# A change to a kernel

A Trainium2 kernel in raw Bass. Each change is traced through the code before it is run; then its result is given, and at the end why.

## The inputs

From the reference program:

~~~python
kernel_name = 'mk_decoder_preln_d1_seqx_r8_b1c0e4'
~~~

The reference program's inputs, by name, type and shape:

~~~text
x: float32 [16, 128, 256]
ctx_2048: float32 [16, 128, 256]
L0_attn_W_qkv: float32 [256, 768]
L0_attn_b_qkv: float32 [768]
L0_attn_W_out: float32 [256, 256]
L0_attn_b_out: float32 [256]
L0_xattn_Wh: float32 [2, 128, 128]
L0_xattn_wg_w: float32 [256, 256]
L0_xattn_wo_w: float32 [256, 256]
L0_xattn_gn_gamma: float32 [256]
L0_xattn_gn_beta: float32 [256]
L0_ffn_W_up: float32 [256, 256]
L0_ffn_W_down: float32 [256, 256]
L0_ffn_W_gate: float32 [8, 256]
L0_ffn_W_expert: float32 [256, 256]
~~~

## The kernel

This version passes the check below. Parts that the changes do not touch are left out, as marked.

~~~python
from contextlib import ExitStack
import concourse.bass as bass
from concourse import mybir
ALU = mybir.AluOpType
ACT = mybir.ActivationFunctionType
F32 = mybir.dt.float32
F32R = mybir.dt.float32r
BF16 = mybir.dt.bfloat16
AX_X = mybir.AxisListType.X
P = 128
LN_EPS = 1e-5
GN_EPS = 1e-3
WINDOW = 64
HEADS = 16
DH = 16
ATT_SCALE = float(DH) ** -0.5
def kernel_body(nc, x, ctx_in, first_in, w_qkv, const_in, weights_in, mask_in, out):
    B, S, D = x.shape
    KT = D // P
    TPC = 2
    NC = B // TPC
    TOK = TPC * P
# ... lines 23 to 26 left out
    W2 = KT * D
    E = weights_in.shape[1] // KT - 6 * D
    W_EX = KT * (D + E)
    STEPS = NC - 2
    PART = (3 * W2 + W_EX) // STEPS
    assert S == P and D == 2 * P and NW == 2 and PART * STEPS == 3 * W2 + W_EX
    with ExitStack() as ctx:
        def sb(name, shape, dt=F32):
            return ctx.enter_context(nc.sbuf_tensor(name, shape, dt))
        def pb(name):
            return ctx.enter_context(nc.psum_tensor(name, [P, 512], F32))
        def sem(name):
# ... lines 39 to 41 left out
        x_all = sb("x_all", [P, NC, TPC * D])
        v_all = sb("v_all", [P, NC, KT, TOK])
# ... lines 44 to 48 left out
        w_raw = sb("w_raw", [P, 2 * W2 + STEPS * PART])
# ... lines 50 to 53 left out
        mask_sb = sb("mask_sb", [P, P + WINDOW], BF16)
        zeros = sb("zeros", [P, 2 * P], BF16)
        minus_half, minus_one, ln_eps, gn_eps = (
# ... lines 57 to 66 left out
        rsum = sb("rsum", [P, TPC, HEADS])
        att = sb("att", [P, TPC, D])
        attT = pair("attT", [P, KT, TOK])
        x1n = sb("x1n", [P, TPC, D])
# ... lines 71 to 83 stand in the diff
        on = sb("on", [P, TPC, D])
        yT = sb("yT", [P, KT, TOK])
        z_full = sb("z_full", [P, KT, TOK])
        zT = pair("zT", [P, KT, TOK])
        x2n = sb("x2n", [P, TPC, D])
        x2nT = pair("x2nT", [P, KT, TOK])
        uT = pair("uT", [P, KT, TOK])
        moe = sb("moe", [P, TPC, D])
# ... lines 92 to 104 left out
        def part_of(packed, first, width):
            return tuple(p.rearrange("p a b -> p (a b)")[:, first:first + KT * width]
                         .rearrange("p (k n) -> p k n", k=KT) for p in (packed[0][:, :, :], packed[1][:, :, :]))
        wout = tuple(p[:, 0] for p in wag)
        wg = tuple(p[:, 1] for p in wag)
        wo = part_of(later, 0, D)
        wup = part_of(later, W2, D)
        wdn = part_of(later, 2 * W2, D)
        wex = part_of(later, 3 * W2, D + E)
        s_bank = [pb("s_bank0"), pb("s_bank1")]
        t_bank = [pb("t_bank0"), pb("t_bank1")]
# ... lines 116 to 123 stand in the diff
        gram_ps, gram_sb_done, gram_hi, gram_lo = map(sem, "gram_ps gram_sb_done gram_hi gram_lo".split())
        hT_ps, k_ps, q_ps, v_ps, attT_ps, y_ps = map(sem, "hT_ps k_ps q_ps v_ps attT_ps y_ps".split())
        x1nT_ps, w_ps, qp_ps, vx_ps, sc_ps = map(sem, "x1nT_ps w_ps qp_ps vx_ps sc_ps".split())
        s_ps, pT_ps, pv_ps = map(sem, "s_ps pT_ps pv_ps".split())
        k_sb, q_sb, v_sb, x1_sb, w_sb, qp_sb, vx_sb = map(sem, "k_sb q_sb v_sb x1_sb w_sb qp_sb vx_sb".split())
        hT_hi, hT_lo, attT_hi, attT_lo, x1nT_hi, x1nT_lo = map(
            sem, "hT_hi hT_lo attT_hi attT_lo x1nT_hi x1nT_lo".split())
        max_sb, sub_sb, exp_sb, pT_sb, rsum_sb, att_sb = map(sem, "max_sb sub_sb exp_sb pT_sb rsum_sb att_sb".split())
        kh_dma = sem("kh_dma")
# ... lines 133 to 139 stand in the diff
        x2nT_hi, x2nT_lo, uT_hi, uT_lo = map(sem, "x2nT_hi x2nT_lo uT_hi uT_lo".split())
        top_sb, ld_sb, es_sb, ed_sb, ei_sb, rw_sb, moe_sb, acc_sb, out_sb = map(
            sem, "top_sb ld_sb es_sb ed_sb ei_sb rw_sb moe_sb acc_sb out_sb".split())
        st_out = sem("st_out")
        out_dram = out.rearrange("(c t) s d -> s c t d", t=TPC)
        x_dram = x.rearrange("(c t) s d -> s c t d", t=TPC)
        def tiles(ap):
            return ap.rearrange("p (t d) -> p t d", t=TPC)
        def halves(bank, n=512):
            return bank[:, 0:n].rearrange("p (k n) -> p k n", k=KT)
        UNITS = TPC * KT
        NK = HPH
        VX_BANKS = [g_bank[0], t_bank[1], g_bank[0], t_bank[1], g_bank[0], g_bank[0], s_bank[1], g_bank[1]]
        WAKE = 26
        DVE_BLOCKS, ACT_BLOCKS, POOL_BLOCKS = range(0, 5), range(5, 7), range(7, 8)
        EX_BANKS = (s_bank[1], g_bank[0])
        block = ctx.enter_context(nc.Block())
        @block.sync
# ... lines 158 to 168 stand in the diff
                for h in range(HPH):
                    rows = slice(DH * h, DH * h + DH)
# ... lines 171 to 176 stand in the diff
                sp.dma_start(ctxT[:, :, :], ctx_in[c]).then_inc(ld_ctx, 16)
            with sp.Fori(0, NC) as c:
                sp.wait_ge(out_sb, c + 1)
                sp.dma_start(out_dram[:, c], tiles(x_all[:, c, :])).then_inc(st_out, 16)
            sp.wait_ge(st_out, 16 * NC)
        @block.gpsimd
        def _(pool):
            pool.memset(zeros[:, :], 0.0).then_inc(zeros_set, 1)
            pool.memset(minus_half[:, :], -0.5)
            pool.memset(minus_one[:, :], -1.0)
            pool.memset(ln_eps[:, :], LN_EPS)
            pool.memset(gn_eps[:, :], GN_EPS).then_inc(small_set, 1)
            pool.wait_ge(small_set, 1)
            def rsqrt(c, mv, ve, rs, ag, pe, ps, eps):
                pool.wait_ge(ag, TPC * (c + 1))
                pool.tensor_tensor(ve[:, :], mv[:, :, 1], eps[:, :], ALU.add).then_inc(pe, 1)
                pool.wait_ge(pe, c + 1)
                pool.tensor_tensor(rs[:, :], ve[:, :], minus_half[:, :], ALU.pow).then_inc(ps, 1)
            def norm1(c):
                rsqrt(c, mv1, ve1, rs1, ag1, pe1, ps1, ln_eps)
            def add_bias(c):
                pool.wait_ge(hn_sb, TPC * (c + 1))
                for t in range(TPC):
# ... lines 200 to 205 stand in the diff
                pool.tensor_tensor(later[1][:, s, :], raw, later[0][:, s, :].bitcast(F32),
                                   ALU.subtract).then_inc(later_lo, 1)
            norm1(0)
            pool.memset(v_pairs[:, :, :, :, :, :], 0.0).then_inc(pool_const, 1)
            pool.wait_ge(pool_const, 1)
            for h in range(2):
                rows = slice(WINDOW * h, WINDOW * h + WINDOW)
                pool.memset(v_pairs[rows, :, :, :, h, DH:VW], 1.0).then_inc(pool_const, 1)
                pool.wait_ge(pool_const, 2 + h)
            pool.wait_ge(ld_first, 16)
            pool.wait_ge(k_sb, 1)
            for h in POOL_BLOCKS:
                pool.tensor_tensor(k_heads[:, :, h, :], kT[:, :, :],
# ... lines 219 to 225 stand in the diff
                pool.wait_ge(wag_hi, m + 1)
                pool.tensor_tensor(wag[1][:, m], raw, wag[0][:, m].bitcast(F32), ALU.subtract).then_inc(wag_lo, 1)
            split_wag(0)
            split_wag(1)
            pool.wait_ge(ld_const, 16)
            add_bias(0)
            add_bias(1)
            def attention(i, first, more):
                if more:
# ... lines 235 to 237 left out
                if first:
# ... lines 239 to 241 left out
                    pool.tensor_tensor(gram[1][:, :, :], gram_sb[:, :, :], gram[0][:, :, :].bitcast(F32),
                                       ALU.subtract).then_inc(gram_lo, 1)
                rsqrt(i, mv2, ve2, rs2, ag2, pe2, ps2, ln_eps)
            attention(0, True, True)
            with pool.Fori(1, NC - 2) as i:
# ... lines 247 to 274 stand in the diff
                                   ALU.add).then_inc(acc_sb, 1)
# ... lines 276 to 295 stand in the diff
            add_moe(NC - 1)
        @block.scalar
        def _(act):
            act.dma_start(first_sb[:, :], first_in).then_inc(ld_first, 16)
            act.dma_start(const_sb[:, :], const_in).then_inc(ld_const, 16)
            def copy_out(c, filled, bank, dst, done):
                act.wait_ge(filled, c + 1)
                act.activation(dst, halves(bank), ACT.Copy).then_inc(done, 1)
            def hT_out(c):
                copy_out(c, hT_ps, g_bank[0], hT[0][:, :, :], hT_hi)
            def k_out(c, bank):
                act.wait_ge(k_ps, c + 1)
                for k in range(KT):
                    last = act.activation(kT[:, k, :], halves(bank)[:, k, :], ACT.Identity,
                                          bias=bqk_sb[:, KT + k:KT + k + 1])
                last.then_inc(k_sb, 1)
            def q_out(c, bank):
                act.wait_ge(q_ps, c + 1)
                for k in range(KT):
                    last = act.activation(qT[:, k, :], halves(bank)[:, k, :], ACT.Identity,
                                          bias=bqk_sb[:, k:k + 1])
                last.then_inc(q_sb, 1)
            def exps(i, u):
                act.wait_ge(sub_sb, UNITS * i + u + 1)
                p = probs[u % 2]
                act.activation(p[:, :, :], p[:, :, :], ACT.Exp, scale=ATT_SCALE).then_inc(exp_sb, 1)
            def probsT_out(i, u):
                act.wait_ge(pT_ps, UNITS * i + u + 1)
                act.activation(probsT[u % 2][:, :], t_bank[u % 2][:, :], ACT.Copy).then_inc(pT_sb, 1)
            def gate_out(c, bank):
                act.wait_ge(w_ps, c + 1)
                act.activation(wT_all[:, :, c, :], halves(bank), ACT.Relu).then_inc(w_sb, 1)
            def attention(i, first, last):
# ... lines 329 to 334 left out
                if not last:
                    k_out(i + 1, g_bank[1])
                probsT_out(i, 1)
                exps(i, 3)
                if not last:
                    act.wait_ge(s_ps, UNITS * (i + 1))
                    q_out(i + 1, g_bank[0])
                probsT_out(i, 2)
                if not first:
                    copy_out(i - 1, x1nT_ps, g_bank[1], x1nT[0][:, :, :], x1nT_hi)
                probsT_out(i, 3)
# ... lines 346 to 358 stand in the diff
                act.activation(wqkv[0][:, :, m * D:(m + 1) * D], wqkv_raw[:, :, m * D:(m + 1) * D],
                               ACT.Copy).then_inc(wqkv_hi, 1)
                if m == 1:
                    hT_out(0)
            k_out(0, g_bank[1])
            act.wait_ge(k_sb, 1)
            for h in ACT_BLOCKS:
                act.activation(k_heads[:, :, h, :], kT[:, :, :], ACT.Copy,
                               scale=head_rows[:, h:h + 1]).then_inc(first_keys, 1)
            q_out(0, g_bank[0])
# ... lines 369 to 379 left out
            copy_out(NC - 1, qp_ps, s_bank[1], qpT[:, :, :], qp_sb)
            values_out(4)
            gate_out(NC - 1, s_bank[0])
            for c in range(5, NC):
                values_out(c)
            def y_out(c):
                act.wait_ge(yT_ps, c + 1)
                if type(c) is not int or c > 0:
                    act.wait_ge(z_sb, KT * c)
# ... lines 389 to 396 stand in the diff
                for t in range(TPC):
                    act.activation(on[:, t, :], bank[:, t * D:(t + 1) * D], ACT.Identity,
                                   scale=rs[:, t:t + 1], bias=shift[:, t:t + 1]).then_inc(on_sb, 1)
            def z_hi(c):
                if type(c) is not int or c > 0:
                    act.wait_ge(z_ps, c)
                act.wait_ge(z_sb, KT * (c + 1))
                act.activation(zT[0][:, :, :], z_full[:, :, :], ACT.Copy).then_inc(zT_hi, 1)
            def x2nT_out(c):
                copy_out(c, x2nT_ps, t_bank[1], x2nT[0][:, :, :], x2nT_hi)
# ... lines 407 to 412 left out
            def moe_out(c):
                act.wait_ge(rw_sb, c + 1)
                for t, bank in enumerate(EX_BANKS):
                    act.activation(moe[:, t, :], bank[:, 0:D], ACT.Copy, scale=rw[:, t:t + 1]).then_inc(moe_sb, 1)
            on_out(0, o_bank)
            on_out(1, t_bank[1], 1)
            y_out(0)
# ... lines 420 to 445 stand in the diff
        @block.vector
        def _(dve):
            def norm_stats(c, src, bn, mv, ag, source=None):
                dve.wait_ge(ld_x0, 16)
                if source is not None:
                    dve.wait_ge(source, c + 1)
                for t in range(TPC):
                    dve.bn_stats(bn[:, t, :], src(t))
                dve.drain()
                for t in range(TPC):
                    dve.bn_aggr(mv[:, t, :], bn[:, t, :]).then_inc(ag, 1)
            def normalize(c, src, dst, mv, rs, ps, done):
                dve.wait_ge(ps, c + 1)
                for t in range(TPC):
                    dve.tensor_scalar(dst[:, t, :], src(t), mv[:, t, 0:1], rs[:, t:t + 1],
                                      ALU.subtract, ALU.mult).then_inc(done, 1)
            def x_tile(c):
                return lambda t: x_all[:, c, t * D:(t + 1) * D]
            def lo_out(c, hi_done, bank, parts, done):
                dve.wait_ge(hi_done, c + 1)
                dve.tensor_tensor(parts[1][:, :, :], halves(bank), parts[0][:, :, :].bitcast(F32),
                                  ALU.subtract).then_inc(done, 1)
            def soften(i, u, started):
                bank = s_bank[u % 2][:, :].rearrange("p (h k) -> p h k", h=HPH)
                dve.wait_ge(s_ps, UNITS * i + u + 1)
                dve.tensor_reduce(rowmax[:, u % 2, :], bank, AX_X, ALU.max).then_inc(max_sb, 1)
                dve.wait_ge(max_sb, UNITS * i + u + 1)
                if started or u >= 2:
                    dve.wait_ge(pT_ps, UNITS * i + u - 1)
                dve.tensor_tensor(probs[u % 2][:, :, :], bank,
                                  rowmax[:, u % 2, :].unsqueeze(2).broadcast_to([P, HPH, WINDOW]),
                                  ALU.subtract).then_inc(sub_sb, 1)
            def v_out(c, bank):
                dve.wait_ge(v_ps, c + 1)
                if type(c) is not int or c > 0:
                    dve.wait_ge(pv_ps, UNITS * c)
                src = bank[:, :].rearrange("p (t j h d) -> p t j h d", t=TPC, h=2, d=DH)
                bias = bv_sb.rearrange("p (j h d) -> p j h d", h=2, d=DH)
                for w in range(NW):
                    for h in range(2):
                        wr = slice(WINDOW * w, WINDOW * w + WINDOW)
                        hr = slice(WINDOW * h, WINDOW * h + WINDOW)
                        last = dve.tensor_tensor(
                            v_pairs[hr, :, w, :, h, 0:DH], src[wr, :, :, h, :],
                            bias[wr, :, h, :].unsqueeze(1).broadcast_to([WINDOW, TPC, PAIRS, DH]), ALU.add)
                last.then_inc(v_sb, 1)
            def att_out(i, t):
                o = o_bank[:, 0:HEADS * VW].rearrange("p (h v) -> p h v", v=VW)
                dve.wait_ge(pv_ps, UNITS * i + KT * (t + 1))
                dve.reciprocal(rsum[:, t, :], o[:, :, DH]).then_inc(rsum_sb, 1)
                dve.wait_ge(rsum_sb, TPC * i + t + 1)
                dve.tensor_tensor(att[:, t, :].rearrange("p (h d) -> p h d", d=DH), o[:, :, 0:DH],
                                  rsum[:, t, :].unsqueeze(2).broadcast_to([P, HEADS, DH]),
                                  ALU.mult).then_inc(att_sb, 1)
            def norm1_stats(c):
                norm_stats(c, x_tile(c), bn1, mv1, ag1)
            def norm1(c):
                normalize(c, x_tile(c), hn, mv1, rs1, ps1, hn_sb)
            def norm2(c):
                normalize(c, x_tile(c), x1n, mv2, rs2, ps2, x1n_sb)
            def norm2_stats(c):
                norm_stats(c, x_tile(c), bn2, mv2, ag2, x1_sb)
            def attention(i, first, more, last):
                soften(i, 0, not first)
# ... lines 510 to 516 stand in the diff
                if not first:
                    norm2(i - 1)
# ... lines 519 to 524 stand in the diff
                if not last:
                    v_out(i + 1, g_bank[0])
                lo_out(i, attT_hi, s_bank[1], attT, attT_lo)
                if more:
# ... lines 529 to 531 left out
                dve.tensor_tensor(x_all[:, i, :], (s_bank[0] if last else g_bank[1])[:, :], x_all[:, i, :],
                                  ALU.add).then_inc(x1_sb, 1)
            norm1_stats(0)
            norm1(0)
            dve.wait_ge(ld_wqkv, 16)
            for n, m in enumerate((1, 0, 2)):
                dve.wait_ge(wqkv_hi, n + 1)
                at = slice(m * D, (m + 1) * D)
                dve.tensor_tensor(wqkv[1][:, :, at], wqkv_raw[:, :, at], wqkv[0][:, :, at].bitcast(F32),
# ... lines 541 to 557 stand in the diff
            attention(NC - 2, False, False, False)
            attention(NC - 1, False, False, True)
            norm2_stats(NC - 1)
            norm2(NC - 1)
            lo_out(NC - 1, x1nT_hi, t_bank[0], x1nT, x1nT_lo)
            dve.wait_ge(sc_ps, NC)
            dve.tensor_tensor(dec[:, :], c_bank[:, 0:KT * P], decay, ALU.mult).then_inc(dec_sb, 1)
            dve.wait_ge(dec_sb, 1)
            dve.scalar_tensor_tensor(out=dabs[:, :], in0=dec[:, :], scalar=-1.0, in1=dec[:, :],
                                     op0=ALU.mult, op1=ALU.max).then_inc(abs_sb, 1)
            dve.wait_ge(abs_sb, 1)
# ... lines 569 to 582 stand in the diff
                                         in1=uT[0][:, :, :].bitcast(F32), op0=ALU.max,
                                         op1=ALU.subtract).then_inc(uT_lo, 1)
            def route(c):
                dve.wait_ge(ld_x0, 16)
                dve.wait_ge(ex_ps, c + 1)
                for t, bank in enumerate(EX_BANKS):
                    dve.max(top[:, t, :], bank[:, D:D + E]).then_inc(top_sb, 1)
                dve.wait_ge(top_sb, TPC * (c + 1))
                dve.tensor_tensor(ldiff[:, :], top[:, :, 1], top[:, :, 0], ALU.subtract).then_inc(ld_sb, 1)
            def weigh(c):
                dve.wait_ge(es_sb, c + 1)
                dve.tensor_scalar(eden[:, :], esec[:, :], 1.0, None, ALU.add).then_inc(ed_sb, 1)
                dve.wait_ge(ed_sb, c + 1)
                dve.reciprocal(einv[:, :], eden[:, :]).then_inc(ei_sb, 1)
                dve.wait_ge(ei_sb, c + 1)
                for t in range(TPC):
                    last = dve.scalar_tensor_tensor(out=rw[:, t:t + 1], in0=esec[:, t:t + 1], scalar=einv[:, t:t + 1],
                                                    in1=einv[:, t:t + 1], op0=ALU.mult, op1=ALU.add)
                last.then_inc(rw_sb, 1)
            def finish(c):
# ... lines 603 to 642 stand in the diff
            def turn(bank, src, done):
                for k in range(KT):
                    for t in range(TPC):
# ... lines 646 to 653 stand in the diff
                        pe.matmul(dst, w[0][:, k, at], srcT[0][:, k, :], start=(k == 0), stop=False)
                        pe.matmul(dst, w[1][:, k, at], srcT[0][:, k, :], start=False, stop=False)
                    if lo is not None and f == 0:
# ... lines 657 to 663 stand in the diff
                    pe.matmul(bank, srcT[0][:, k, rows], w[0][:, k, col:col + width], start=(k == 0), stop=False)
                    pe.matmul(bank, srcT[0][:, k, rows], w[1][:, k, col:col + width], start=False, stop=False)
                if lo is not None:
                    pe.wait_ge(*lo)
                for k in range(KT):
                    last = pe.matmul(bank, srcT[1][:, k, rows], w[0][:, k, col:col + width],
                                     start=False, stop=(k == KT - 1))
                return last
            def tokens(bank, srcT, w, col, done, lo=None):
                for t in range(TPC):
                    last = rows_by(bank[:, t * D:(t + 1) * D], srcT, w, t, D, col, lo if t == 0 else None)
                last.then_inc(done, 1)
            def scores(i, u, started):
                t, k = divmod(u, KT)
                bank = s_bank[u % 2]
                if started or u >= 2:
                    pe.wait_ge(sub_sb, UNITS * i + u - 1)
# ... lines 681 to 694 left out
            def turn_probs(i, u, started):
                pe.wait_ge(exp_sb, UNITS * i + u + 1)
                if started or u >= 2:
                    pe.wait_ge(pT_sb, UNITS * i + u - 1)
# ... lines 699 to 702 left out
            def values(i, u, started):
                t, k = divmod(u, KT)
                pe.wait_ge(pT_sb, UNITS * i + u + 1)
# ... lines 706 to 709 left out
                for j in range(HPH // 2):
                    pair = k * HPH // 2 + j
                    for w in range(NW):
                        last = pe.matmul(
                            o_bank[WINDOW * w:WINDOW * (w + 1), pair * 2 * VW:(pair + 1) * 2 * VW],
                            probsT[u % 2][:, j * P + WINDOW * w:j * P + WINDOW * (w + 1)],
                            v_pairs[:, t, w, pair, :, :].rearrange("p h v -> p (h v)"), start=True, stop=True)
                last.then_inc(pv_ps, 1)
# ... lines 718 to 725 stand in the diff
                    pe.matmul(dst, gram[0][:, h, :], x1nT[0][:, h, :], start=True, stop=False)
                    pe.matmul(dst, gram[1][:, h, :], x1nT[0][:, h, :], start=False, stop=False)
                    last = pe.matmul(dst, gram[0][:, h, :], x1nT[1][:, h, :], start=False, stop=True)
                last.then_inc(qp_ps, 1)
            def cross_scores(c, src, loaded):
                pe.wait_ge(qp_sb, c + 1)
                if loaded is not None:
                    pe.wait_ge(loaded, 16 * (c + 1))
                for t in range(TPC):
                    for h in range(KT):
                        last = pe.matmul(c_bank[:, h * P:(h + 1) * P], src[:, h, t * P:(t + 1) * P],
                                         qpT[:, h, t * P:(t + 1) * P], start=False, stop=True,
                                         skip_group_check=True)
                last.then_inc(sc_ps, 1)
            def cross_values(c):
                if VX_BANKS[c] in VX_BANKS[:c]:
                    pe.wait_ge(vx_sb, max(b for b in range(c) if VX_BANKS[b] is VX_BANKS[c]) + 1)
# ... lines 743 to 747 left out
            def attention(i, first, last):
# ... lines 749 to 781 left out
                if not last:
                    pe.wait_ge(q_sb, i + 2)
                    tokens(g_bank[0], hT, wqkv, 2 * D, v_ps)
                values(i, 2, started)
# ... lines 786 to 796 stand in the diff
                    for h in range(KT):
                        mm = pe.matmul(g_bank[1][:, h * P:(h + 1) * P], whT_sb[:, h, :], whT_sb[:, h, :],
                                       start=True, stop=True)
                    mm.then_inc(gram_ps, 1)
                pe.wait_ge(att_sb, TPC * (i + 1))
                pe.wait_ge(sub_sb, UNITS * (i + 1))
                turn(s_bank[1], att, attT_ps)
                if first:
                    pe.wait_ge(wag_lo, 1)
# ... lines 806 to 817 stand in the diff
            for _ in range(WAKE):
                pe.matmul(c_bank[:, 0:KT * P], zeros[:, 0:P], zeros[:, 0:KT * P], start=True, stop=True,
                          skip_group_check=True)
            pe.wait_ge(ld_first, 16)
            pe.wait_ge(hn_sb, TPC)
            turn(g_bank[0], hn, hT_ps)
# ... lines 824 to 826 left out
            features(g_bank[1], wqkv, D, hT, k_ps, (hT_lo, 1))
# ... lines 828 to 832 left out
            pe.wait_ge(pool_const, 3)
            pe.wait_ge(ld_mask, 16)
# ... lines 835 to 841 left out
            pe.wait_ge(ld_ctx_all, 16)
# ... lines 843 to 846 left out
            turn(t_bank[0], x1n, x1nT_ps)
# ... lines 848 to 851 left out
            cross_queries(NC - 1, s_bank[1])
            cross_values(4)
            cross_scores(NC - 1, v_all[:, NC - 1], None)
# ... lines 855 to 862 stand in the diff
                mm.then_inc(o_ps, 1)
            def norm_turn(c):
                pe.wait_ge(on_sb, TPC * (c + 1))
                if type(c) is not int or c > 0:
                    pe.wait_ge(yT_sb, KT * c)
                turn(t_bank[0], on, yT_ps)
            def second(j, head, tail, turns, more):
                if head:
                    pe.wait_ge(x2n_sb, TPC * j)
                    if type(j) is not int or j > 1:
                        pe.wait_ge(x2nT_lo, j - 1)
                    turn(t_bank[1], x2n, x2nT_ps)
                if tail:
                    pe.wait_ge(zT_hi, j + 1)
                    if type(j) is not int or j > 0:
                        pe.wait_ge(x2_sb, j)
                    tokens(g_bank[1], zT, wo, 0, z_ps, (zT_lo, j + 1))
                if head:
                    pe.wait_ge(x2nT_hi, j)
                    if type(j) is not int or j > 1:
                        pe.wait_ge(uT_lo, j - 1)
                    features(s_bank[0], wup, 0, x2nT, up_ps, (x2nT_lo, j))
                if turns:
                    norm_turn(j + 1)
                if head:
                    if type(j) is not int or j > 1:
                        pe.wait_ge(moe_sb, TPC * (j - 1))
                    else:
                        pe.wait_ge(x2_sb, 2)
                    for t, bank in enumerate(EX_BANKS):
                        mm = rows_by(bank[:, 0:D + E], x2nT, wex, t, D + E, 0)
                    mm.then_inc(ex_ps, 1)
                if more:
                    cross_out(j + 2)
                if head:
                    pe.wait_ge(uT_hi, j)
                    if type(j) is not int or j > 1:
                        pe.wait_ge(out_sb, j - 1)
                    tokens(c_bank, uT, wdn, 0, dn_ps, (uT_lo, j))
            pe.wait_ge(aT_sb, 1)
            pe.wait_ge(later_lo, STEPS)
            pe.wait_ge(vx_sb, 4)
            cross_out(0)
            cross_out(1, t_bank[1])
            cross_values(5)
            cross_values(6)
# ... lines 909 to 915 stand in the diff
            tokens(g_bank[1], zT, wo, 0, z_ps, (zT_lo, 1))
# ... lines 917 to 922 stand in the diff
                second(j, True, True, True, True)
            second(NC - 2, True, True, True, False)
            second(NC - 1, True, True, False, False)
            second(NC, True, False, False, False)
# ... lines 927 to 981 left out
~~~

## The check

Each version is built for the chip and then run in the instruction-level simulator with its race detector on. The run must end, and the outputs must be finite and agree with the reference within bounds. A version can fail by a data race, a semaphore race, a deadlock, NaN or inf, wrong values, a read of memory that it has not written, or a refusal by the build. The simulator fills memory that was never written with NaN and refuses most reads of bytes that still belong to an earlier tile.

## Change 1, to the kernel above

~~~diff
--- before.py
+++ after.py
@@ -71,13 +71,15 @@
         x1nT = pair("x1nT", [P, KT, TOK])
         qpT = sb("qpT", [P, KT, TOK])
         ctxT = sb("ctxT", [P, KT, TOK])
-        bn1, bn2, bn4 = (sb(f"bn{n}", [P, TPC, 6]) for n in (1, 2, 4))
-        mv1, mv2, mv4 = (sb(f"mv{n}", [P, TPC, 2]) for n in (1, 2, 4))
-        rs1, rs2, rs4 = (sb(f"rs{n}", [P, TPC]) for n in (1, 2, 4))
-        ve1, ve2, ve4 = (sb(f"ve{n}", [P, TPC]) for n in (1, 2, 4))
-        norm_of_o = [tuple(sb(f"{n}{m}", [P, TPC, w] if w else [P, TPC]) for n, w in
-                           (("bno", 6), ("mvo", 2), ("veo", 0), ("rso", 0), ("neg_mean", 0), ("shift", 0)))
-                     for m in range(2)]
+        bn1, bn2 = (sb(f"bn{n}", [P, TPC, 6]) for n in (1, 2))
+        mv1, mv2 = (sb(f"mv{n}", [P, TPC, 2]) for n in (1, 2))
+        rs1, rs2 = (sb(f"rs{n}", [P, TPC]) for n in (1, 2))
+        ve1, ve2 = (sb(f"ve{n}", [P, TPC]) for n in (1, 2))
+        def norm_set(m):
+            return tuple(sb(f"{n}{m}", [P, TPC, w] if w else [P, TPC]) for n, w in
+                         (("bn", 6), ("mv", 2), ("ve", 0), ("rs", 0), ("neg_mean", 0), ("shift", 0)))
+        norm_o = norm_set("_o0"), norm_set("_o1")
+        norm_x2 = norm_set("_x2")
         dec = sb("dec", [P, KT * P])
         dabs = sb("dabs", [P, KT * P])
         aT = sb("aT", [P, KT, P])
@@ -116,8 +118,8 @@
         o_bank = pb("o_bank")
         g_bank = [pb("g_bank0"), pb("g_bank1")]
         c_bank = pb("c_bank")
-        ld_x0, ld_x, ld_ctx, ld_ctx_all, ld_first, ld_wqkv, ld_mask, ld_const, ld_w = map(
-            sem, "ld_x0 ld_x ld_ctx ld_ctx_all ld_first ld_wqkv ld_mask ld_const ld_w".split())
+        ld_x0, ld_x1, ld_x, ld_ctx, ld_ctx_all, ld_first, ld_wqkv, ld_mask, ld_const, ld_wag, ld_w = map(
+            sem, "ld_x0 ld_x1 ld_x ld_ctx ld_ctx_all ld_first ld_wqkv ld_mask ld_const ld_wag ld_w".split())
         zeros_set, small_set, pool_const, first_keys = map(sem, "zeros_set small_set pool_const first_keys".split())
         wqkv_hi, wqkv_lo, wag_hi, wag_lo, later_hi, later_lo = map(
             sem, "wqkv_hi wqkv_lo wag_hi wag_lo later_hi later_lo".split())
@@ -133,7 +135,7 @@
         ag1, pe1, ps1, hn_sb, xb_sb = map(sem, "ag1 pe1 ps1 hn_sb xb_sb".split())
         ag2, pe2, ps2, x1n_sb = map(sem, "ag2 pe2 ps2 x1n_sb".split())
         ag3, nm3, pe3, ps3, sh3, on_sb = map(sem, "ag3 nm3 pe3 ps3 sh3 on_sb".split())
-        ag4, pe4, ps4, x2n_sb = map(sem, "ag4 pe4 ps4 x2n_sb".split())
+        ag4, nm4, pe4, ps4, sh4, x2n_sb = map(sem, "ag4 nm4 pe4 ps4 sh4 x2n_sb".split())
         dec_sb, abs_sb, aT_sb = map(sem, "dec_sb abs_sb aT_sb".split())
         o_ps, yT_ps, z_ps, x2nT_ps, up_ps, ex_ps, dn_ps = map(sem, "o_ps yT_ps z_ps x2nT_ps up_ps ex_ps dn_ps".split())
         yT_sb, z_sb, zT_hi, zT_lo, x2_sb = map(sem, "yT_sb z_sb zT_hi zT_lo x2_sb".split())
@@ -158,11 +160,11 @@
         def _(sp):
             sp.dma_start(tiles(x_all[:, 0, :]), x_dram[:, 0]).then_inc(ld_x0, 16)
             sp.dma_start(wqkv_raw[:, :, :], w_qkv.rearrange("(k p) n -> p k n", p=P)).then_inc(ld_wqkv, 16)
+            sp.dma_start(tiles(x_all[:, 1, :]), x_dram[:, 1]).then_inc(ld_x1, 16)
             sp.dma_start(mask_sb[:, :], mask_in).then_inc(ld_mask, 16)
-            sp.dma_start(x_all[:, 1:NC, :].rearrange("p c (t d) -> p c t d", t=TPC), x_dram[:, 1:NC]).then_inc(ld_x, 16)
-            sp.dma_start(w_raw[:, :], weights_in[:, 0:w_raw.shape[1]]).then_inc(ld_w, 16)
+            sp.dma_start(w_raw[:, 0:2 * W2], weights_in[:, 0:2 * W2]).then_inc(ld_wag, 16)
+            sp.dma_start(x_all[:, 2:NC, :].rearrange("p c (t d) -> p c t d", t=TPC), x_dram[:, 2:NC]).then_inc(ld_x, 16)
             sp.dma_start(ctxT[:, :, :], ctx_in[0]).then_inc(ld_ctx, 16)
-            sp.dma_start(v_all[:, :, :, :], ctx_in.rearrange("c p k n -> p c k n")).then_inc(ld_ctx_all, 16)
             def spread_keys(c):
                 sp.wait_ge(k_sb, c + 1)
                 sp.wait_ge(s_ps, UNITS * c)
@@ -171,6 +173,8 @@
                     sp.dma_start(k_heads[rows, :, h, :], kT[rows, :, :]).then_inc(kh_dma, 16)
             sp.wait_ge(first_keys, HPH)
             spread_keys(1)
+            sp.dma_start(w_raw[:, 2 * W2:], weights_in[:, 2 * W2:]).then_inc(ld_w, 16)
+            sp.dma_start(v_all[:, :, :, :], ctx_in.rearrange("c p k n -> p c k n")).then_inc(ld_ctx_all, 16)
             with sp.Fori(1, NC - 1) as c:
                 spread_keys(c + 1)
                 sp.wait_ge(sc_ps, c)
@@ -200,6 +204,7 @@
                     xt = x_all[:, c, t * D:(t + 1) * D]
                     pool.tensor_tensor(xt, xt, bout_sb, ALU.add).then_inc(xb_sb, 1)
             def split_later(s):
+                pool.wait_ge(ld_w, 16)
                 raw = w_raw[:, 2 * W2:].rearrange("p (a b) -> p a b", b=PART)[:, s, :]
                 pool.tensor_copy(later[0][:, s, :], raw).then_inc(later_hi, 1)
                 pool.wait_ge(later_hi, s + 1)
@@ -219,7 +224,7 @@
                                    head_rows[:, h:h + 1].unsqueeze(2).broadcast_to([P, KT, TOK]),
                                    ALU.mult).then_inc(first_keys, 1)
             norm1(1)
-            pool.wait_ge(ld_w, 16)
+            pool.wait_ge(ld_wag, 16)
             def split_wag(m):
                 raw = w_raw[:, m * W2:(m + 1) * W2].rearrange("p (k n) -> p k n", k=KT)
                 pool.tensor_copy(wag[0][:, m], raw).then_inc(wag_hi, 1)
@@ -247,28 +252,28 @@
                 attention(i, False, True)
             attention(NC - 2, False, False)
             attention(NC - 1, False, False)
+            def scale_and_shift(c, tensors, ag, nm, pe, ps, sh, eps):
+                _, mv, ve, rs, neg_mean, shift = tensors
+                pool.wait_ge(ag, TPC * (c + 1))
+                if type(c) is not int or c > 0:
+                    pool.wait_ge(sh, c)
+                pool.tensor_tensor(neg_mean[:, :], mv[:, :, 0], minus_one[:, :], ALU.mult).then_inc(nm, 1)
+                rsqrt(c, mv, ve, rs, ag, pe, ps, eps)
+                pool.wait_ge(nm, c + 1)
+                pool.wait_ge(ps, c + 1)
+                pool.tensor_tensor(shift[:, :], neg_mean[:, :], rs[:, :], ALU.mult).then_inc(sh, 1)
             def norm3(c, which=0):
-                _, mv, ve, rs, neg_mean, shift = norm_of_o[which]
-                pool.wait_ge(ag3, TPC * (c + 1))
-                if type(c) is not int:
-                    pool.wait_ge(sh3, c)
-                pool.tensor_tensor(neg_mean[:, :], mv[:, :, 0], minus_one[:, :], ALU.mult).then_inc(nm3, 1)
-                rsqrt(c, mv, ve, rs, ag3, pe3, ps3, gn_eps)
-                pool.wait_ge(nm3, c + 1)
-                pool.wait_ge(ps3, c + 1)
-                pool.tensor_tensor(shift[:, :], neg_mean[:, :], rs[:, :], ALU.mult).then_inc(sh3, 1)
+                scale_and_shift(c, norm_o[which], ag3, nm3, pe3, ps3, sh3, gn_eps)
             def gate(c):
                 if type(c) is not int or c > 0:
                     pool.wait_ge(zT_lo, c)
                 for k in range(KT):
                     pool.wait_ge(yT_sb, KT * c + k + 1)
                     pool.tensor_tensor(z_full[:, k, :], yT[:, k, :], wT_all[:, k, c, :], ALU.mult).then_inc(z_sb, 1)
-            def gate_lo(c):
-                pool.wait_ge(zT_hi, c + 1)
-                pool.tensor_tensor(zT[1][:, :, :], z_full[:, :, :], zT[0][:, :, :].bitcast(F32),
-                                   ALU.subtract).then_inc(zT_lo, 1)
             def norm4(c):
-                rsqrt(c, mv4, ve4, rs4, ag4, pe4, ps4, ln_eps)
+                if type(c) is not int or c > 0:
+                    pool.wait_ge(x2n_sb, TPC * c)
+                scale_and_shift(c, norm_x2, ag4, nm4, pe4, ps4, sh4, ln_eps)
             def add_moe(c):
                 pool.wait_ge(moe_sb, TPC * (c + 1))
                 pool.tensor_tensor(x_all[:, c, :], x_all[:, c, :], moe[:, :, :].rearrange("p t d -> p (t d)"),
@@ -276,20 +281,20 @@
             norm3(0)
             norm3(1, 1)
             gate(0)
-            gate_lo(0)
             gate(1)
-            gate_lo(1)
             norm3(2)
             norm4(0)
             norm4(1)
             gate(2)
-            gate_lo(2)
-            with pool.Fori(2, NC - 1) as j:
-                norm3(j + 1)
-                add_moe(j - 2)
+            norm3(3)
+            add_moe(0)
+            with pool.Fori(2, NC - 2) as j:
                 norm4(j)
                 gate(j + 1)
-                gate_lo(j + 1)
+                norm3(j + 2)
+                add_moe(j - 1)
+            norm4(NC - 2)
+            gate(NC - 1)
             add_moe(NC - 3)
             norm4(NC - 1)
             add_moe(NC - 2)
@@ -346,13 +351,11 @@
                 if first:
                     act.wait_ge(gram_ps, 1)
                     act.activation(gram_sb[:, :, :], halves(g_bank[1], KT * P), ACT.Copy).then_inc(gram_sb_done, 1)
-                elif not last:
-                    gate_out(i - 1, g_bank[1])
+                else:
+                    copy_out(i - 1, qp_ps, t_bank[0], qpT[:, :, :], qp_sb)
                 copy_out(i, attT_ps, s_bank[1], attT[0][:, :, :], attT_hi)
                 if not first:
-                    copy_out(i - 1, qp_ps, t_bank[0], qpT[:, :, :], qp_sb)
-                    if last:
-                        gate_out(i - 1, g_bank[1])
+                    gate_out(i - 1, g_bank[1])
             act.wait_ge(ld_first, 16)
             act.wait_ge(ld_wqkv, 16)
             for m in (1, 0, 2):
@@ -389,8 +392,16 @@
                 for k in range(KT):
                     act.activation(yT[:, k, :], halves(t_bank[0])[:, k, :], ACT.Identity,
                                    scale=gb_sb[:, k:k + 1], bias=gb_sb[:, KT + k:KT + k + 1]).then_inc(yT_sb, 1)
+            def x2n_out(c):
+                rs, shift = norm_x2[3], norm_x2[5]
+                act.wait_ge(sh4, c + 1)
+                if type(c) is not int or c > 0:
+                    act.wait_ge(x2nT_ps, c)
+                for t in range(TPC):
+                    act.activation(x2n[:, t, :], x_all[:, c, t * D:(t + 1) * D], ACT.Identity,
+                                   scale=rs[:, t:t + 1], bias=shift[:, t:t + 1]).then_inc(x2n_sb, 1)
             def on_out(c, bank, which=0):
-                rs, shift = norm_of_o[which][3], norm_of_o[which][5]
+                rs, shift = norm_o[which][3], norm_o[which][5]
                 act.wait_ge(sh3, c + 1)
                 if type(c) is not int or c > 0:
                     act.wait_ge(yT_ps, c)
@@ -420,26 +431,30 @@
             y_out(1)
             z_hi(0)
             z_hi(1)
+            x2n_out(0)
             on_out(2, o_bank)
             x2nT_out(0)
             u_out(0)
             y_out(2)
+            x2n_out(1)
             exp_out(0)
             z_hi(2)
-            moe_out(0)
             with act.Fori(2, NC - 1) as j:
                 x2nT_out(j - 1)
                 on_out(j + 1, o_bank)
+                moe_out(j - 2)
                 u_out(j - 1)
                 y_out(j + 1)
+                x2n_out(j)
                 exp_out(j - 1)
                 z_hi(j + 1)
-                moe_out(j - 1)
             x2nT_out(NC - 2)
+            moe_out(NC - 3)
             u_out(NC - 2)
+            x2n_out(NC - 1)
             exp_out(NC - 2)
+            x2nT_out(NC - 1)
             moe_out(NC - 2)
-            x2nT_out(NC - 1)
             u_out(NC - 1)
             exp_out(NC - 1)
             moe_out(NC - 1)
@@ -510,7 +525,11 @@
                 soften(i, 1, not first)
                 if not last:
                     lo_out(i + 1, hT_hi, g_bank[0], hT, hT_lo)
-                if not first:
+                if first:
+                    dve.wait_ge(ld_const, 16)
+                    dve.wait_ge(pool_const, 3)
+                    v_out(0, g_bank[1])
+                else:
                     norm2_stats(i - 1)
                 soften(i, 2, not first)
                 soften(i, 3, not first)
@@ -519,6 +538,8 @@
                 att_out(i, 0)
                 if not first:
                     lo_out(i - 1, x1nT_hi, g_bank[1], x1nT, x1nT_lo)
+                if first:
+                    dve.wait_ge(ld_x, 16)
                 if more:
                     norm1_stats(i + 2)
                 att_out(i, 1)
@@ -541,17 +562,14 @@
                                   ALU.subtract).then_inc(wqkv_lo, 1)
                 if m == 1:
                     lo_out(0, hT_hi, g_bank[0], hT, hT_lo)
+            dve.wait_ge(ld_x1, 16)
+            norm1_stats(1)
             dve.wait_ge(ld_first, 16)
             dve.wait_ge(k_sb, 1)
             for h in DVE_BLOCKS:
                 dve.tensor_scalar(k_heads[:, :, h, :], kT[:, :, :], head_rows[:, h:h + 1], None,
                                   ALU.mult).then_inc(first_keys, 1)
-            dve.wait_ge(ld_x, 16)
-            norm1_stats(1)
             norm1(1)
-            dve.wait_ge(ld_const, 16)
-            dve.wait_ge(pool_const, 3)
-            v_out(0, g_bank[1])
             attention(0, True, True, False)
             with dve.Fori(1, NC - 2) as i:
                 attention(i, False, True, False)
@@ -569,14 +587,16 @@
             dve.tensor_scalar(aT[:, :, :].rearrange("p k n -> p (k n)"), dabs[:, :], 1.0, None,
                               ALU.max).then_inc(aT_sb, 1)
             def o_stats(c, bank, which=0):
-                bn, mv = norm_of_o[which][0:2]
+                bn, mv = norm_o[which][0:2]
                 norm_stats(c, lambda t: bank[:, t * D:(t + 1) * D], bn, mv, ag3, o_ps)
             def x2_out(c, bank):
                 dve.wait_ge(z_ps, c + 1)
                 dve.tensor_tensor(x_all[:, c, :], bank[:, :], x_all[:, c, :], ALU.add).then_inc(x2_sb, 1)
-                norm_stats(c, x_tile(c), bn4, mv4, ag4, x2_sb)
-            def norm4(c):
-                normalize(c, x_tile(c), x2n, mv4, rs4, ps4, x2n_sb)
+                norm_stats(c, x_tile(c), norm_x2[0], norm_x2[1], ag4, x2_sb)
+            def z_lo(c):
+                dve.wait_ge(zT_hi, c + 1)
+                dve.tensor_tensor(zT[1][:, :, :], z_full[:, :, :], zT[0][:, :, :].bitcast(F32),
+                                  ALU.subtract).then_inc(zT_lo, 1)
             def u_lo(c):
                 dve.wait_ge(uT_hi, c + 1)
                 dve.scalar_tensor_tensor(out=uT[1][:, :, :], in0=halves(s_bank[0]), scalar=0.0,
@@ -603,40 +623,38 @@
                 dve.wait_ge(dn_ps, c + 1)
                 dve.wait_ge(acc_sb, c + 1)
                 dve.tensor_tensor(x_all[:, c, :], c_bank[:, :], x_all[:, c, :], ALU.add).then_inc(out_sb, 1)
-            def second(j, x2nT_of, add_to, stats_of, finishes):
-                if x2nT_of is not None:
-                    lo_out(x2nT_of, x2nT_hi, t_bank[1], x2nT, x2nT_lo)
-                if add_to is not None:
-                    x2_out(add_to, g_bank[1])
-                if finishes is not None:
-                    finish(finishes)
-                if x2nT_of is not None:
-                    u_lo(x2nT_of)
-                if add_to is not None:
-                    norm4(add_to)
-                if stats_of is not None:
-                    o_stats(stats_of, o_bank)
-                if x2nT_of is not None:
-                    route(x2nT_of)
-                    weigh(x2nT_of)
+            def second(j, head, tail, more, gated):
+                if head:
+                    lo_out(j - 1, x2nT_hi, t_bank[1], x2nT, x2nT_lo)
+                if tail:
+                    x2_out(j, g_bank[1])
+                u_lo(j - 1)
+                finish(j - 2)
+                route(j - 1)
+                if more:
+                    o_stats(j + 2, o_bank)
+                if gated:
+                    z_lo(j + 1)
+                weigh(j - 1)
             o_stats(0, o_bank)
             o_stats(1, t_bank[1], 1)
+            z_lo(0)
             o_stats(2, o_bank)
+            z_lo(1)
             x2_out(0, g_bank[1])
-            norm4(0)
+            dve.wait_ge(sh4, 1)
             x2_out(1, s_bank[1])
             lo_out(0, x2nT_hi, t_bank[1], x2nT, x2nT_lo)
             u_lo(0)
-            norm4(1)
+            route(0)
             o_stats(3, o_bank)
-            route(0)
+            z_lo(2)
             weigh(0)
-            second(2, 1, 2, 4, 0)
-            with dve.Fori(3, NC - 2) as j:
-                second(j, j - 1, j, j + 2, j - 2)
-            second(NC - 2, NC - 3, NC - 2, None, NC - 4)
-            second(NC - 1, NC - 2, NC - 1, None, NC - 3)
-            second(NC, NC - 1, None, None, NC - 2)
+            with dve.Fori(2, NC - 2) as j:
+                second(j, True, True, True, True)
+            second(NC - 2, True, True, False, True)
+            second(NC - 1, True, True, False, False)
+            second(NC, True, False, False, False)
             finish(NC - 1)
         @block.tensor
         def _(pe):
@@ -646,8 +664,8 @@
                         last = pe.transpose(bank[:, k * TOK + t * P:k * TOK + t * P + P],
                                             src[:, t, k * P:(k + 1) * P], ident)
                 last.then_inc(done, 1)
-            def features(bank, w, col, srcT, done, lo=None):
-                for f in range(KT):
+            def features(bank, w, col, srcT, done, lo=None, of=range(KT)):
+                for f in of:
                     at = slice(col + f * P, col + (f + 1) * P)
                     dst = bank[:, f * TOK:(f + 1) * TOK]
                     for k in range(KT):
@@ -657,7 +675,8 @@
                         pe.wait_ge(*lo)
                     for k in range(KT):
                         last = pe.matmul(dst, w[0][:, k, at], srcT[1][:, k, :], start=False, stop=(k == KT - 1))
-                last.then_inc(done, 1)
+                if f == KT - 1:
+                    last.then_inc(done, 1)
             def rows_by(bank, srcT, w, t, width, col, lo=None):
                 rows = slice(t * P, (t + 1) * P)
                 for k in range(KT):
@@ -718,8 +737,8 @@
             def cross_turn(c):
                 pe.wait_ge(x1n_sb, TPC * (c + 1))
                 turn(g_bank[1], x1n, x1nT_ps)
-            def cross_gate(c, bank):
-                features(bank, wg, 0, x1nT, w_ps)
+            def cross_gate(c, bank, of=range(KT)):
+                features(bank, wg, 0, x1nT, w_ps, of=of)
             def cross_queries(c, bank):
                 for h in range(KT):
                     dst = bank[:, h * TOK:(h + 1) * TOK]
@@ -786,11 +805,10 @@
                 values(i, 3, started)
                 if not first:
                     pe.wait_ge(x1nT_lo, i)
+                    pe.wait_ge(pT_sb, UNITS * (i + 1) - 1)
+                    cross_queries(i - 1, t_bank[0])
                     if not last:
-                        cross_gate(i - 1, g_bank[1])
-                    pe.wait_ge(pT_sb, UNITS * (i + 1) - 1)
-                    if last:
-                        cross_queries(i - 1, t_bank[0])
+                        cross_gate(i - 1, g_bank[1], range(0, 1))
                 else:
                     pe.wait_ge(ld_const, 16)
                     pe.wait_ge(k_sb, i + 2)
@@ -806,12 +824,12 @@
                     pe.wait_ge(gram_sb_done, 1)
                 else:
                     if not last:
-                        cross_queries(i - 1, t_bank[0])
+                        cross_gate(i - 1, g_bank[1], range(1, KT))
+                    cross_scores(i - 1, ctxT[:, :, :], ld_ctx)
+                    if not last:
                         pe.wait_ge(w_sb, i)
                 pe.wait_ge(attT_hi, i + 1)
                 tokens(s_bank[0] if last else g_bank[1], attT, wout, 0, y_ps, (attT_lo, i + 1))
-                if not first:
-                    cross_scores(i - 1, ctxT[:, :, :], ld_ctx)
                 if last:
                     cross_gate(i - 1, g_bank[1])
             pe.wait_ge(zeros_set, 1)
@@ -855,8 +873,10 @@
             pe.wait_ge(x1_sb, NC)
             cross_gate(NC - 1, s_bank[0])
             def cross_out(c, bank=o_bank):
-                if type(c) is not int or c > 1:
+                if type(c) is not int or c > 2:
                     pe.wait_ge(on_sb, TPC * c)
+                elif c == 2:
+                    pe.wait_ge(on_sb, TPC)
                 for h in range(KT):
                     mm = pe.matmul(bank[:, :].rearrange("p (t h e) -> p t h e", t=TPC, h=KT)[:, :, h, :],
                                    aT[:, h, :], v_all[:, c, h, :], start=True, stop=True)
@@ -909,7 +929,6 @@
             pe.wait_ge(w_sb, NC - 1)
             cross_values(7)
             norm_turn(0)
-            pe.wait_ge(vx_sb, NC)
             cross_out(2)
             norm_turn(1)
             pe.wait_ge(zT_hi, 1)
@@ -917,6 +936,7 @@
             pe.wait_ge(zT_hi, 2)
             tokens(s_bank[1], zT, wo, 0, z_ps, (zT_lo, 2))
             pe.wait_ge(w_sb, NC)
+            pe.wait_ge(vx_sb, NC)
             second(1, True, False, True, True)
             second(2, True, True, True, True)
             with pe.Fori(3, NC - 2) as j:
~~~

### Trace

1. Inventory, in diff order.
- Norm tensors are regrouped: `norm_o` (two sets) and `norm_x2`; `norm_x2` gains `neg_mean` and `shift`.
- New semaphores: `ld_x1`, `ld_wag`, `nm4`, `sh4`.
- SP: x is loaded as chunks 0, 1 and 2:NC. `w_raw` is split at 2*W2. The `w_raw` tail and `v_all` load after `spread_keys(1)`.
- Pool: `split_later` waits `ld_w`, `split_wag` follows `ld_wag`, `scale_and_shift` is shared, `gate_lo` is gone, and the loop is rotated.
- ACT: the q' copy now precedes the attT copy and the gate copy; `x2n_out` is new; `moe_out` moves.
- DVE: `v_out(0)` moves into `attention(0)`, `norm1_stats(1)` moves earlier, `z_lo` is new, `second` is reordered.
- PE: the gate is built in two halves, `cross_queries` and `cross_scores` move earlier, `cross_out(2)` waits less, and the `vx_sb` NC wait moves later.

2. Sizes. `VX_BANKS` has eight entries indexed by chunk, so NC=8, TPC=2, KT=2, UNITS=4. `w_raw` has 2*W2 + 3*W2 + W_EX = KT*(6D+E) columns, which is the width from which E is derived. So `weights_in[:, 2*W2:]` matches `w_raw[:, 2*W2:]`. SBUF growth is some tens of bytes per partition. Names such as `bn_x2` and `neg_mean_o0` are distinct from `bn1` and `x2n`.

3. Can the late `w_raw` load deadlock? SP waits for `k_sb` 2 and `s_ps` 4. These need `hn` of chunk 1, whose pool work `norm1(1)` precedes `split_wag`. Pool reaches `split_later` only inside attention (hidden call), and scores of chunk 0 need no pool work from there. `split_later` itself waits `ld_w`, so the tail is read after landing.

4. x chunks. `norm1_stats(1)` follows `dve.wait_ge(ld_x1, 16)`; `norm1_stats(2)` follows `ld_x`. Overwriting `mv1` for chunk 1: pool read chunk 0 before `ps1` 1, which DVE awaited in `norm1(0)`. `hn` is rewritten only by `norm1(1)`, still after `k_sb` 1. `add_bias(c)` waits `hn_sb`, hence the load.

5. `v_out(0)` reads `g_bank[1]`, now after `soften(0,0)`, `soften(0,1)` and `lo_out(1,…)`. Does anything write that bank first? k of chunk 1 goes there (`k_out(i + 1, g_bank[1])`). Formerly `sub_sb` 1 or `hT_lo` 2 implied the read was finished; now neither does. `sub_sb` 3 and `v_sb` 1 still do. The PE's waits before that write, and the head of `values`, are in left-out lines, so neither a race nor its absence can be shown. This is residual risk. On liveness, `lo_out(1)` needs the hn turn, also hidden; soften 2 already stood behind the same `lo_out`.

6. Middle attention, i=3. PE waits `x1nT_lo` 3 and `pT_sb` 15. The latter is `probsT_out(3,2)`, the last reader of `t_bank[0]`, so `cross_queries(2, t_bank[0])` may write. Gate half 0 goes to `g_bank[1]`, whose x1nT readers ended by `x1nT_lo` 3. Half 1 starts with `start=True` in the same bank; the Trainium skill's PSUM page says this clears bits, not data, and half 0 has already stopped. `if f == KT - 1` gives exactly one `w_ps` increment.

7. Does ACT's new order cycle? ACT: q' copy (`qp_ps` 3), attT copy (`attT_ps` 4), gate copy (`w_ps` 3). PE: queries, half 0, attT turn, half 1, `cross_scores` (`qp_sb` 3), then `w_sb` 3 and y. Every producer is ahead. `ld_ctx` 48 needs SP to have passed `spread_keys(3)` (`k_sb` 4, `s_ps` 12) and `sc_ps` 2, all from attention(2). For i=7, PE does y in `s_bank[0]` and then the whole gate in `g_bank[1]`; ACT has already copied attT. For i=1, `w_ps` 1 arrives alike.

8. Second phase start. `cross_out(2)` waits `on_sb` 2: `on_out(0)` has read `o_bank`, and `on_out(1)` reads `t_bank[1]`. DVE's `o_stats(0)` precedes it through `ag3`→`sh3`. `v_all` chunk 2 is covered by `vx_sb` 4. `o_stats(2)` overwrites set 0 only after `o_ps` 3, hence after `sh3` 1 and after the ACT reads.

9. The moved `vx_sb` NC wait: `tokens(g_bank[1], …)` overwrites the bank of `cross_values(7)`. It follows `pe.wait_ge(zT_hi, 1)`, and `z_hi(0)` stands after `values_out(7)` on ACT, which the skill's tensor engine page calls strict FIFO. The same holds for `s_bank[1]` with `zT_hi` 2. Ex matmuls into `g_bank[0]` follow the moved wait itself.

10. `norm_x2` reuse. Formerly `ps4` held DVE; what protects `mv` now? For chunk 1, `dve.wait_ge(sh4, 1)`. For chunk j, `lo_out(j-1)` awaits `x2nT_hi` j, which implies the turn, `x2n_sb` 2j and `sh4` j. `rs` and `shift` are protected by pool's `x2n_sb` TPC*c wait. `neg_mean` is written and read on pool with `nm` and `sh` waits. `x2n` is rewritten after `x2nT_ps` c.

11. x_all[c]: ACT reads it after `sh4` c+1, following `x2_sb`. `add_moe(c)` writes after `moe_sb`, and `moe_out(c)` is behind `x2n_out(c)` on ACT.

12. `z_lo` moved from pool to DVE. `zT[1]` of chunk c is rewritten after `zT_hi` c+1, and `z_hi(c)` awaited `z_ps` c. `gate(c)` awaits `zT_lo` c, so both readers of `z_full` are done.

13. First trips. ACT `z_hi(1)` needs `z_ps` 1, which needs `zT_lo` 1 from DVE `z_lo(0)`, placed before `o_stats(2)`. `x2_out(0)`→pool `norm3(2)`, `norm4(0)`→`sh4` 1→ACT `x2n_out(0)`→`x2n_sb` 2→`norm4(1)`. `gate(2)` needs `y_out(2)`, behind `u_out(0)`, which needs `x2nT_lo` 1 after `x2_out(1)`; that does not need `norm4(1)`. The chain is open.

14. Trip j=2. PE needs `moe_sb` 2 before ex(1); ACT `moe_out(0)` awaits `rw_sb` 1 from `weigh(0)`, already passed. DVE `finish(0)` needs `acc_sb` 1; pool `add_moe(0)` follows `norm3(3)`. DVE `route(1)` precedes `z_lo(3)`, matching ACT's `exp_out(1)` before `z_hi(3)`. `weigh(1)` comes after `finish(0)`, so `rw_sb` 2 implies `acc_sb` 1 and `moe` and `rw` may be rewritten. `esec` is rewritten after `route(c)`, itself behind `weigh(c-1)`.

15. Ends. Pool: norm3 0..7, norm4 0..7, gate 0..7, add_moe 0..7, once each. DVE: `z_lo` 0,1,2 then 3..7; `o_stats` 0..3 then 4..7. ACT tail: `x2nT_out(7)` before `moe_out(6)` needs PE past second(7), whose `out_sb` 6 comes from `finish(5)`, and `add_moe(5)` needs `moe_out(5)`, already earlier. `ex_ps` 8 needs `moe_sb` 14 from `moe_out(6)`, which needs only `weigh(6)`. It ends.

16. Weighing. No printed line yields a failure. The new ACT path computes x*rs − mean*rs, the same value. The riskiest shown access is y's bank reuse after `cross_values(7)`, closed by `pe.wait_ge(zT_hi, 1)`. The open point is `g_bank[1]` under the delayed `v_out(0)`, which would be a data race if the hidden PE order lacks a `v_sb` wait. The forecast is a pass with that reservation.

Verdict before the run: it passes the check (chance of passing: 69 in 100).

### Result

The version passed the check.

## Why change 1 passed

A near version failed with a data race:

~~~text
RaceCondition: Single-core race (core 0)
WRITE(mask_sb) without proper synchronization with prior op WRITE(mask_sb) that updates ld_mask to 16, but this WRITE only waited on ld_mask >= 0. Both are SDMA packets (numbered per (queue, engine) ring, over the whole run, in the order their producers registered them): prior is packets on HWDGE queue of SP (qSPDynamicHW) engines 0,1,2,3,4,5,6,7,8,9,10,11,12,13,14,15 (#2 on engine 0); current is packets on HWDGE queue of SP (qSPDynamicHW) engines 0,1,2,3,4,5,6,7,8,9,10,11,12,13,14,15 (#4 on engine 0): same ring (engine 0), but no packet from #2 up to (not including) #4 carries DMB or WB, and  [cut]
[cut]
~~~

From that version to this one:

~~~diff
--- before.py
+++ after.py
@@ -161,5 +161,4 @@
             sp.dma_start(tiles(x_all[:, 0, :]), x_dram[:, 0]).then_inc(ld_x0, 16)
             sp.dma_start(wqkv_raw[:, :, :], w_qkv.rearrange("(k p) n -> p k n", p=P)).then_inc(ld_wqkv, 16)
-            sp.dma_start(mask_sb[:, :], mask_in).then_inc(ld_mask, 16)
             sp.dma_start(tiles(x_all[:, 1, :]), x_dram[:, 1]).then_inc(ld_x1, 16)
             sp.dma_start(mask_sb[:, :], mask_in).then_inc(ld_mask, 16)
@@ -273,4 +272,6 @@
                     pool.tensor_tensor(z_full[:, k, :], yT[:, k, :], wT_all[:, k, c, :], ALU.mult).then_inc(z_sb, 1)
             def norm4(c):
+                if type(c) is not int or c > 0:
+                    pool.wait_ge(x2n_sb, TPC * c)
                 scale_and_shift(c, norm_x2, ag4, nm4, pe4, ps4, sh4, ln_eps)
             def add_moe(c):
~~~

It most easily breaks where one buffer is written twice with nothing between. In the near version SP issues `sp.dma_start(mask_sb[:, :], mask_in).then_inc(ld_mask, 16)` twice, once on each side of the `ld_x1` load. The message names this pair: a WRITE of `mask_sb` against a prior WRITE that takes `ld_mask` to 16, while the later one "only waited on ld_mask >= 0". Both sit on the SP queue. The message finds no barrier on their ring, and the Trainium skill's DMA page says the same: two DMAs through one engine or queue are not ordered, only a completion wait orders them. This version issues the load once, so `pe.wait_ge(ld_mask, 16)` has one writer behind it.

The second differing hunk closes another place. Pool's `norm4` rewrites `rs` and `shift` of `norm_x2`, which ACT reads in `x2n_out`. `pool.wait_ge(x2n_sb, TPC * c)` holds Pool until ACT has finished chunk c-1. Without it, `norm4(1)` needs `ag4` 4, and DVE reaches that after `dve.wait_ge(sh4, 1)`, which does not wait for ACT. That would likely be a race too, but the message does not show it; not run alone.

On a chip. No chip run of this version is shown, and a pass in the simulator leaves that open.

The trace in hindsight. The forecast was right. Step 10 decided the largest shown risk, with the `x2n_sb` wait. The trace never counted the `mask_sb` loads; one remains. Step 2, "some tens of bytes per partition": the net addition is `neg_mean` and `shift` for `norm_x2`, two [P, 2] F32 tensors, 16 bytes of data. Step 16, "y's bank reuse after `cross_values(7)`", is false: that access is the `zT` by `wo` product with `z_ps`; y is the attention output in `attention`. Steps 3 and 5 rested on left-out lines. The result settles, for the simulator only, the doubt of step 5 about `g_bank[1]` under the delayed `v_out(0)`; its ordering line is not printed.

To carry over. When a change splits or reorders a run of DMA loads, check that each destination is loaded once or that a completion wait separates two writes of it. When a result moves to another engine, check that the writer of its scale and shift waits for the new reader.
